# A change to a kernel

A Trainium2 kernel in Tile for eight cores. Each change is traced through the code before it is run; then its result is given, and at the end why.

## The inputs

From the reference program:

~~~python
kernel_name = 'mk_adj_resnorm_d4_adj_r2_6e0825'
~~~

The reference program's inputs, by name, type and shape, before any split over the cores:

~~~text
x: bfloat16 [8, 1024, 64]
adj: bfloat16 [1024, 1024]
L0_gnn_H: bfloat16 [1024, 64]
L0_gnn_W: bfloat16 [64, 64]
L0_gnn_W_ind: bfloat16 [64, 64]
L0_gnn_a_node: bfloat16 [64]
L0_gnn_a_gn: bfloat16 [64]
L0_gnn_a_ge: bfloat16 [64]
L0_gnn_fcW: bfloat16 [64, 128]
L0_gnn_fcb: bfloat16 [128]
L0_gnn_av: bfloat16 [128]
L1_gnn_Wh: bfloat16 [8, 64, 128]
L1_gnn_bh: bfloat16 [8, 128]
L1_gnn_W_out: bfloat16 [1024, 64]
L1_gnn_b_out: bfloat16 [64]
L2_gnn_intervention_value: bfloat16 [1, 64]
L2_gnn_W1: bfloat16 [64, 128]
L2_gnn_b1: bfloat16 [64]
L2_gnn_W2: bfloat16 [64, 64]
L2_gnn_b2: bfloat16 [64]
L3_gnn_W: bfloat16 [64, 64]
L3_gnn_a: bfloat16 [128]
~~~

## The kernel

This version passes the check below. Parts that the changes do not touch are left out, as marked.

~~~python
import numpy as np
import ml_dtypes
import concourse.bass as bass
import concourse.tile as tile
from concourse import mybir
F32 = mybir.dt.float32
BF = mybir.dt.bfloat16
ACT = mybir.ActivationFunctionType
ALU = mybir.AluOpType
AX = mybir.AxisListType
_N_CORES = 8
_GROUPS = [list(range(8))]
_SLOTS = 12
_NEG = -1.0e30
def input_shard_spec():
    return {"x": (("core_a", "core_b", "hbm"), None, None)}
def _windows():
    w = (1.0 + np.arange(1024)) ** -0.5
    w = w / w.mean()
    p = np.clip(0.00390625 * w[:, None] * w[None, :], 0.0, 1.0)
    np.fill_diagonal(p, 1.0)
    pg = np.stack([1.0 - np.prod(1.0 - p[g * 64:(g + 1) * 64], axis=0) for g in range(16)])
# ... lines 23 to 34 left out
    off = np.concatenate([[0], np.cumsum(nb)]) * 128
    return ([int(v) for v in nb], [int(v) for v in nbg], lo.tolist(), wid.tolist(),
            [int(v) for v in top], [int(v) for v in off[:-1]], int(off[-1]))
_NB, _NBG, _LO, _WID, _TOP, _OFF, _SLT = _windows()
_WMAX = max(128, max(max(w) for w in _WID[:4]))
_OKN = 651
_ALL = 127.5
def _constants():
    idx = np.arange(128)
    tri = np.tile(np.triu(np.ones((64, 64), np.float32)), (2, 1))
# ... lines 45 to 49 left out
    iota = np.tile(np.arange(256, dtype=np.float32), (128, 1))
# ... lines 51 to 55 left out
    for k, v in parts.items():
        offs[k] = (n, n + v.shape[1])
        cols.append(v)
        n += v.shape[1]
    return np.ascontiguousarray(np.concatenate(cols, 1)), offs
def kernel(tc, ins, outs):
    _emit(tc, ins, outs, None)
def _emit(tc, ins, outs, dbg):
    nc = tc.nc
    V, S, G, T = nc.vector, nc.scalar, nc.gpsimd, nc.tensor
    def mm(out, lhsT, rhs, start=True, stop=True):
        return T.matmul(out, lhsT, rhs, start=start, stop=stop, skip_group_check=True)
    from contextlib import ExitStack
    with ExitStack() as ctx:
        cp = ctx.enter_context(tc.sbuf_pool(name="consts", bufs=1))
        wp = ctx.enter_context(tc.sbuf_pool(name="work", bufs=1))
        rp = ctx.enter_context(tc.sbuf_pool(name="rot", bufs=2))
        pp = ctx.enter_context(tc.psum_pool(name="psum", bufs=1))
        def pa(name):
            return pp.tile([128, 1024], F32, name=name, tag="A", bufs=2)
        def pb(shape, name, dt=F32):
            return pp.tile(shape, dt, name=name, tag="B", bufs=3)
        def pc_(shape, name, dt=F32):
            return pp.tile(shape, dt, name=name, tag="C", bufs=1)
        home = {}
        def sb(shape, name, dt=BF, tag=None, pool=wp):
            tag = tag or name
            return home.setdefault(tag, pool).tile(shape, dt, name=name, tag=tag)
        def cb(shape, name, dt=BF, tag=None):
            return sb(shape, name, dt, tag, cp)
        S.preload_act_table_set("exp_and_others")
        cnp, coff = _constants()
        cst_d = nc.inline_tensor(cnp.astype(ml_dtypes.bfloat16), name="kconst")
        cst = cb([128, cnp.shape[1]], "cst")
        def cc(k, p0=0, p1=128):
            a, b = coff[k]
            return cst[p0:p1, a:b]
        def load(shape, name, src, eng=None, dt=BF):
            t_ = cb(shape, name, dt)
            (eng or nc.sync).dma_start(out=t_[:], in_=src)
            return t_
        col = lambda k: ins[k][:].rearrange("(p o) -> p o", o=1)
        row = lambda k: ins[k][:].rearrange("(o f) -> o f", o=1).to_broadcast([128, 64])
# ... lines 99 to 122 left out
        lod = nc.inline_tensor(np.tile(np.concatenate([np.array(_LO, np.float32).T.reshape(-1),
# ... lines 124 to 130 left out
        adjT = cb([128, 8, 1024], "adjT")
        QQ = cb([128, 8, 2, 8, 64], "QQ")
        for mt in range(8):
            nc.sync.dma_start_transpose(out=adjT[:, mt, :], in_=ins["adj"][:, mt * 128:(mt + 1) * 128])
        rep_d = nc.inline_tensor(np.tile(np.eye(64), (1, 8)).astype(ml_dtypes.bfloat16), name="krep")
        for hf in range(2):
            r = slice(64 - hf * 64, 128 - hf * 64)
            nc.sync.dma_start(out=QQ[r, :, hf, :, :].rearrange("p t h j -> p t (h j)"),
                              in_=rep_d[:, :][:, None, :].to_broadcast([64, 8, 512]))
        bo = load([128, 64], "bo", row("L1_gnn_b_out"), nc.gpsimd)
        iv = load([64, 1], "iv", ins["L2_gnn_intervention_value"][0, :].rearrange("(p o) -> p o", o=1), nc.gpsimd)
        W1 = load([64, 128], "W1", ins["L2_gnn_W1"][:, :], nc.gpsimd)
        W2 = cb([64, 2, 64], "W2")
        nc.gpsimd.dma_start(out=W2[:, 0, :], in_=ins["L2_gnn_W2"][:, :])
        b1 = cb([128, 1], "b1")
        nc.gpsimd.dma_start(out=b1[0:64, :], in_=col("L2_gnn_b1"))
        nc.gpsimd.dma_start(out=b1[64:128, :], in_=col("L2_gnn_b1"))
        b2 = load([64, 1], "b2", col("L2_gnn_b2"), nc.gpsimd)
        b2B = load([128, 64], "b2B", row("L2_gnn_b2"), nc.gpsimd)
        W3 = load([64, 64], "W3", ins["L3_gnn_W"][:, :], nc.gpsimd)
        a3 = load([64, 2], "a3", ins["L3_gnn_a"][:].rearrange("(o p) -> p o", p=64), nc.gpsimd)
        ones = cb([128, 128], "ones")
        G.memset(ones[:], 1.0)
        okt = cb([128, _OKN], "okt")
        okn = [0]
        def okay(src, op, val, eng=None):
            sh = list(src.shape)
            n = int(np.prod(sh[1:]))
            o = okt[0:sh[0], okn[0]:okn[0] + n]
            if len(sh) == 3:
                o = o.rearrange("p (a b) -> p a b", a=sh[1])
            elif len(sh) == 4:
                o = o.rearrange("p (a b c) -> p a b c", a=sh[1], b=sh[2])
            (eng or G).tensor_scalar(o, src, val, None, op)
            okn[0] += n
        navc = cb([128, 1], "navc")
        V.tensor_scalar(navc[:], fca[:, 1:2], -1.0, None, ALU.mult)
        fcbf = cb([128, 1], "fcbf", F32)
        V.tensor_copy(fcbf[:], fca[:, 0:1])
        pidx4 = cb([128, 1], "pidx4", F32)
        V.tensor_scalar(pidx4[:], cc("pidx"), 4.0, None, ALU.add)
        eps = cb([128, 1], "eps", F32)
        V.memset(eps[:], 1e-5)
        def layernorm(pre, outs_, parts=2, ordered=False):
            n = 8 // parts
            for i in range(parts):
                c = slice(i * n, i * n + n)
                st = rp.tile([128, n, 6], F32, name="ln_st", tag="ln_st")
                ag = rp.tile([128, n, 2], F32, name="ln_ag", tag="ln_ag")
                for t in range(n):
                    V.bn_stats(st[:, t, :], pre[:, i * n + t, :])
                for t in range(n):
                    V.bn_aggr(ag[:, t, :], st[:, t, :])
                lnv = rp.tile([128, n], F32, name="ln_ln", tag="ln_ln")
                with tc.issue_after(rstd_i.ins) if ordered and i else ExitStack():
                    S.activation(lnv[:], ag[:, :, 1], ACT.Ln, bias=eps[:])
                rstd = rp.tile([128, n], F32, name="ln_rstd", tag="ln_rstd")
                rstd_i = S.activation(rstd[:], lnv[:], ACT.Exp, scale=-0.5)
                cent = rp.tile([128, n, 64], F32, name="ln_cent", tag="ln_cent")
                V.tensor_tensor(cent[:], pre[:, c, :], ag[:, :, 0:1].to_broadcast([128, n, 64]), ALU.subtract)
                for eng, o in outs_:
                    eng.tensor_tensor(o[:, c, :], cent[:], rstd[:, :, None].to_broadcast([128, n, 64]), ALU.mult)
        ps = pb([64, 1024], "ps_xT", BF)
        for t in range(8):
            T.transpose(ps[:, t * 128:(t + 1) * 128], xn[:, t, :], I128)
        xT = cb([64, 1024], "xT")
        S.activation(xT[:], ps[:], ACT.Copy)
        maskN = cb([128, 8, 2, 64], "maskN")
        V.tensor_scalar(maskN[:, :, 0, :], Hn[:], 0.0, None, ALU.is_gt)
        V.tensor_copy(maskN[:, :, 1, :], maskN[:, :, 0, :])
        ps = pb([128, 512], "ps_mT", BF)
        for t in range(8):
            T.transpose(ps[(t // 4) * 64:(t // 4) * 64 + 64, (t % 4) * 128:(t % 4) * 128 + 128], maskN[:, t, 0, :], I128)
        maskP = cb([128, 512], "maskP")
        V.tensor_copy(maskP[:], ps[:])
        ps = pb([64, 64], "ps_wt", BF)
        T.transpose(ps[:], Wx[:, 0:64], I64)
        WT = cb([64, 64], "WT")
        V.tensor_copy(WT[:], ps[:])
        ps = pb([64, 2], "ps_wa")
        mm(ps[:], WT[:], avec[:])
        V.tensor_copy(Wx[:, 64:66], ps[:])
        bg = tc.high_priority(-4000)
        bg.__enter__()
        pct = pc_([128, 8, 16], "ps_cnt")
        for t in range(8):
            for mt in range(8):
                mm(pct[:, mt, t * 2:t * 2 + 2], adjN[:, t, mt * 128:(mt + 1) * 128], cc("half"))
        mem = sb([128, 8, 16], "mem")
        V.tensor_scalar(mem[:], pct[:], 1.0, None, ALU.min)
        prk_ = pc_([128, 8, 16], "ps_rank")
        for mt in range(8):
            mm(prk_[:, mt, :], cc("triu"), mem[:, mt, :], start=mt == 0, stop=False)
        for mt in range(7):
            mm(prk_[:, mt + 1:8, :], ones[:], mem[:, mt:mt + 1, :].to_broadcast([128, 7 - mt, 16]), start=False)
        key = sb([128, 8, 16], "rkey", F32)
        V.tensor_tensor(key[:], prk_[:], mem[:], ALU.mult)
        V.tensor_tensor(key[:], key[:], lot[:, 0:128].rearrange("p (a g) -> p a g", g=16), ALU.subtract)
        kl = sb([128, 8, 8, 2], "kl")
        V.tensor_copy(kl[:].rearrange("p t m g -> p m t g"), key[:].rearrange("p m (t g) -> p m t g", g=2))
        iotaW = cb([128, _WMAX, 16], "iotaW")
        G.tensor_copy(iotaW[:], cc("iota")[:, 1:_WMAX + 1][:, :, None].to_broadcast([128, _WMAX, 16]))
        LN = cb([128, 2, _SLT], "LN")
        negc = cb([128, 1], "negc", F32)
        V.memset(negc[:], _NEG)
        for t in range(8):
            for hf in range(2):
# ... lines 238 to 242 left out
        def selectors(t):
            W = max(_WID[t])
            if t < 4:
# ... lines 246 to 250 left out
                Sel[t] = [[sel[:, 0:_WID[t][mt], 2 * mt + hf] for hf in range(2)] for mt in range(8)]
                return
            sel = cb([128, sum(_WID[t]), 2], f"sel{t}")
            sl = []
            o = 0
            for mt in range(8):
                W = _WID[t][mt]
# ... lines 258 to 276 left out
        we = sb([128, 8], "we", F32)
        S.activation(we[:].rearrange("p (a t) -> p a t", a=2), sl0[:], ACT.Exp)
        hN = cb([128, 8, 65], "hN")
        S.activation(hN[:].rearrange("p (a t) f -> p a t f", a=2)[:, :, :, 0:64], phv[:, :, :, 0:64], ACT.Copy)
# ... lines 281 to 290 left out
        for hf in range(2):
            r = slice(hf * 64, hf * 64 + 64)
            mm(pcum[r, :], tri[r, :], maskP[r, :])
        rden = sb([128, 1], "rden", F32)
# ... lines 295 to 298 left out
        ex = sb([128, 64], "ex", F32)
        S.activation(ex[:], aggn[:, 1, :], ACT.Exp)
        yN = cb([128, 8, 65], "yN")
        S.activation(yN[:, :, 0:64], psy[:], ACT.Copy)
        G.memset(yN[:, :, 64:65], 1.0)
        keyP = cb([128, 512], "keyP")
        V.tensor_tensor(keyP[:], pcum[:], maskP[:], ALU.mult)
        V.tensor_scalar(ex[:], ex[:], 1.0, -1.0, ALU.min, ALU.add)
        heN = sb([128, 64], "heN")
        V.tensor_tensor(heN[:], ex[:], aggn[:, 1, :], ALU.max)
# ... lines 309 to 320 left out
        t1 = sb([128, 128], "t1")
        S.activation(t1[:], pst[:], ACT.Tanh, bias=fcbf[:])
        OHs = cb([128, 4, 512], "OHs")
        for k in range(3):
# ... lines 325 to 327 left out
        wb = gw[:, 1:2]
        S.activation(wb, pse[:], ACT.Exp)
        pcn = pa("ps_cumN")
        pcnv = pcn[:].rearrange("p (a c) -> p a c", a=2)[:, :, 0:256].rearrange("p a (t e) -> p a t e", t=4)
        for t in range(8):
            r = slice((t // 4) * 64, (t // 4) * 64 + 64)
            mm(pcnv[:, t // 4, t % 4, :], maskP[r, (t % 4) * 128:(t % 4) * 128 + 128], tri[r, :])
        keyN = cb([128, 8, 66], "keyN")
        V.tensor_tensor(keyN[:, :, 0:64].rearrange("p (a t) e -> p a t e", a=2), pcnv,
                        maskN[:, :, 0, :].rearrange("p (a t) e -> p a t e", a=2), ALU.mult)
        rem = sb([128, 8], "rem")
        V.tensor_scalar(rem[:].rearrange("p (a t) -> p a t", a=2), pcnv[:, :, :, 63], 3.0, 0.0, ALU.subtract, ALU.max)
        pbs = pb([128, 8], "ps_base")
        mm(pbs[:], cc("tris"), rem[:])
# ... lines 342 to 371 left out
        bg.__enter__()
        g1, g2 = tc.issue_after(dve_gate.ins), tc.issue_after(pe_gate.ins)
        g1.__enter__()
        g2.__enter__()
# ... lines 376 to 383 left out
        V.tensor_tensor(W0[:], WhT[:, :, None, :].to_broadcast([128, 8, 2, 64]),
                        WhT[:, :, 63:64, None].to_broadcast([128, 8, 2, 64]), ALU.subtract)
        Wb = sb([128, 8, 2, 64], "Wb", BF, "G2")
        V.tensor_copy(Wb[:], W0[:])
# ... lines 388 to 401 left out
        B2 = cb([128, 8, 64], "B2")
        S.activation(B2[:], ps[:], ACT.Copy, scale=0.01)
        def gather(out, t, lhs, bk, swap=False):
            started = set()
            for mt in range(8):
                W = _WID[t][mt]
                for hf in range(2):
                    lo = _LO[2 * t + hf][mt]
                    x0, x1_ = max(lo, bk * 512), min(lo + W, bk * 512 + 512)
                    if x0 < x1_:
                        o = (64 - hf * 64) if swap else hf * 64
                        mm(out[o:o + 64, x0 - bk * 512:x1_ - bk * 512], lhs(mt, hf),
                           Sel[t][mt][hf][:, x0 - lo:x1_ - lo], start=hf not in started, stop=False)
                        started.add(hf)
        def neg(t):
            for bk in range((_NB[t] + 3) // 4):
                pn = pc_([128, 512], "ps_N")
                gather(pn, t, lambda mt, hf: adjT[:, mt, t * 128 + hf * 64:t * 128 + hf * 64 + 64], bk, True)
                for hf in range(2):
                    r = slice(64 - hf * 64, 128 - hf * 64)
                    n = min(_TOP[2 * t + hf] - bk * 512, 512)
                    o = _OFF[t] + bk * 512
                    if n > 0:
                        S.activation(LN[r, hf, o:o + n], pn[r, 0:n], ACT.Identity, scale=-_NEG, bias=negc[r, :])
        for t in (0, 1, 4, 5):
            neg(t)
# ... lines 428 to 433 left out
        for hf in range(2):
            r = slice(hf * 64, hf * 64 + 64)
            mm(plv[:, hf, :, 0:3], I128, hN[:, hf * 4:hf * 4 + 4, 64:65].to_broadcast([128, 4, 3]), stop=False)
            for t in range(4):
                mm(plv[:, hf, t, 3:4], OHn[:, :, hf * 4 + t], hN[:, hf * 4 + t, 64:65], start=False, stop=False)
        for t in range(4):
            for k in range(4):
                for hf in range(2):
                    r = slice(hf * 64, hf * 64 + 64)
                    mm(pgw[:, hf, t, k, :], OHs[r, k, t * 128:(t + 1) * 128], gw[r, :], start=False)
        betaf = sb([128, 8, 4], "betaf", F32)
        beta = sb([128, 8, 4], "beta")
        S.activation(betaf[:].rearrange("p (a t) k -> p a t k", a=2), plv, ACT.Tanh, scale=0.5)
        V.tensor_scalar(beta[:], betaf[:], 0.5, 0.5, ALU.mult, ALU.add)
        U = cb([128, 8, 65, 4], "U")
# ... lines 449 to 452 left out
        for t2 in range(4):
            pD = pa("ps_D")
            pDv = pD[:].rearrange("p (a b k f) -> p a b k f", a=2, b=2, k=4)
            for a in range(2):
                t = t2 * 2 + a
                r = slice((t // 4) * 64, (t // 4) * 64 + 64)
                mm(pDv[:, a, 0, 0:3, :], I128, hN[:, t:t + 1, 0:64].to_broadcast([128, 3, 64]), stop=False)
                mm(pDv[:, a, 0, 3, :], OHn[:, :, t], hN[:, t, 0:64], start=False, stop=False)
                for k in range(4):
                    mm(pDv[:, a, :, k, :], OHs[r, k, (t % 4) * 128:(t % 4) * 128 + 128],
                       aggn[r, :, :].rearrange("p a f -> p (a f)"), start=False)
            tq = slice(t2 * 2, t2 * 2 + 2)
            DA = rp.tile([128, 2, 2, 64, 4], BF, name="DA", tag="P", bufs=3)
            after = tc.issue_after(E_i[t2 - 2].ins) if t2 >= 2 else ExitStack()
            with after:
                S.activation(DA[:].rearrange("p a b f k -> p (a b) k f"), pDv.rearrange("p a b k f -> p (a b) k f"),
                             ACT.Copy)
            z = rp.tile([128, 2, 64, 4], BF, name="z", tag="z")
            V.tensor_tensor(z[:], DA[:, :, 0], beta[:, tq, None, :].to_broadcast([128, 2, 64, 4]), ALU.mult)
            V.tensor_tensor(z[:], z[:], DA[:, :, 1], ALU.add)
            E = rp.tile([128, 2, 64, 4], BF, name="E", tag="E")
# ... lines 474 to 538 left out
            pre = sb([128, 8, 64], "pre", F32, "pre")
            pre_gate = V.tensor_tensor(pre[:], pm[:], q0[:], ALU.add)
            return pre, pre_gate, q0_i
        pre, pre_gate, q0_i = pair_attention(pair, True)
# ... lines 543 to 555 left out
        def turn(a):
            for t in range(a * 4, a * 4 + 4):
                for hf in range(2):
                    r = slice(hf * 64, hf * 64 + 64)
                    g = T.transpose(ps[r, t, :], xa[r, t, :], eye[r, hf * 64:hf * 64 + 64])
            V.tensor_copy(xaX[:, a * 4:a * 4 + 4, :], ps[:, a * 4:a * 4 + 4, :])
            return g
        def query(t):
# ... lines 564 to 568 left out
            prod = rp.tile([128, 8, 64], BF, name="prod", tag="prod")
# ... lines 570 to 578 left out
        def keys(t):
            keys_x(t)
            keys_v(t)
        def keys_x(t):
            for bk in range((_NB[t] + 3) // 4):
                px = pc_([128, 512], "ps_x")
                gather(px, t, lambda mt, hf: xa[:, mt, :], bk)
                for hf in range(2):
                    r = slice(hf * 64, hf * 64 + 64)
                    n = min(_TOP[2 * t + hf] - bk * 512, 512)
                    o = _OFF[t] + bk * 512
                    if n > 0:
                        V.tensor_copy(LN[r, hf, o:o + n], px[r, 0:n])
        def keys_v(t):
            lst = [(b, hf) for b in range(_NB[t]) for hf in range(2) if b < _NBG[2 * t + hf]]
            for c in range(0, len(lst), 8):
                part = lst[c:c + 8]
                pv = pb([128, 8, 64], "ps_V")
                for i, (b, hf) in enumerate(part):
                    mm(pv[:, i, :], LN[:, hf, _OFF[t] + b * 128:_OFF[t] + (b + 1) * 128], eye[:, hf * 64:hf * 64 + 64])
                o = (_OFF[t] // 128) * 2 + c
                g = V.tensor_copy(Vs[:].rearrange("p b a f -> p (b a) f")[:, o:o + len(part), :], pv[:, 0:len(part), :])
            return g
# ... lines 602 to 618 left out
        def scores(t, u):
            pS = pa("ps_S")
            for i, (hf, b) in enumerate(u):
                q = slice(_OFF[t] + b * 128, _OFF[t] + (b + 1) * 128)
                mm(pS[:, i * 512:(i + 1) * 512], LN[:, hf, q], QQ[:, t, hf, :, :].rearrange("p h j -> p (h j)"))
            P = rp.tile([128, 1024], BF, name="P", tag="P", bufs=3)
            n = len(u) * 512
            S.activation(P[:, 0:n], pS[:, 0:n], ACT.Exp)
            return P
        def values(t, u, last, P):
            first = t not in pU
            if first:
                pU[t] = pb([128, 4, 2, 64], "ps_U")
            for i, (hf, b) in enumerate(u):
                for hp in range(4):
                    mm(pU[t][:, hp, hf, :], P[:, i * 512 + hp * 128:i * 512 + hp * 128 + 128],
                       Vs[:, _OFF[t] // 128 + b, hf, :], start=first and i == 0 and hp == 0, stop=False)
        def hidden(t):
            pu = pU.pop(t)
            V.reciprocal(rhA[:, t], pu[:, :, :, 63])
            un = rp.tile([128, 4, 2, 64], BF, name="un", tag="z")
            V.tensor_tensor(un[:], pu[:], rhA[:, t, :, :, None].to_broadcast([128, 4, 2, 64]), ALU.mult)
            pt = pb([128, 512], "ps_uT", BF)
            for hp in range(4):
                T.transpose(pt[:, hp * 128:hp * 128 + 128], un[:, hp, :, :].rearrange("p a f -> p (a f)"), I128)
            ut = rp.tile([128, 8, 64], BF, name="ut", tag="E")
            V.tensor_copy(ut[:].rearrange("p h j -> p (h j)"), pt[:])
            return t, ut
        def hidden2(t, ut):
# ... lines 648 to 653 left out
            R = rp.tile([128, 8, 2, 64], BF, name="R", tag="R", bufs=2)
# ... lines 655 to 666 left out
        HK = cb([66, 1024], "HK", BF, "OHn")
        HQ = cb([66, 1024], "HQ", BF, "OHp")
        G.memset(V2[:, :, 64:65], 1.0)
        G.memset(HK[64:66, :], 1.0)
        def out_prologue(t0, t1):
# ... lines 672 to 677 left out
            hx = rp.tile([128, n, 66], BF, name="hx", tag="prod")
# ... lines 679 to 687 left out
        def out_scores(nh, m2):
            pS = pa("ps_S2")
            cols = slice(nh * 512, nh * 512 + 512)
            for i in range(2):
                mt = 2 * m2 + i
                mm(pS[:, i * 512:i * 512 + 512], HK[:, mt * 128:(mt + 1) * 128], HQ[:, cols], stop=False)
                mm(pS[:, i * 512:i * 512 + 512], I128, negT[:, mt, cols], start=False)
            P = rp.tile([128, 2, 512], BF, name="P", tag="P", bufs=3)
            S.activation(P[:].rearrange("p a b -> p (a b)"), pS[:], ACT.Exp)
            return nh, m2, P
        pO = {}
        def out_values(nh, m2, P):
            if nh not in pO:
                pO[nh] = pb([128, 4, 65], "ps_O")
            for i in range(2):
                mt = 2 * m2 + i
                for t in range(4):
                    mm(pO[nh][:, t, :], P[:, i, t * 128:(t + 1) * 128], V2[:, mt, :],
                       start=m2 == 0 and i == 0 and t == 0, stop=mt == 7)
        def keep_warm(n):
            pw = pc_([128, 512], "ps_warm")
            for _ in range(n):
                mm(pw[:], I128, adjT[:, 0, 0:512])
# ... lines 711 to 713 left out
        def out_finish(a):
            c = slice(a * 4, a * 4 + 4)
            V.reciprocal(ro[:, c], pO[a][:, :, 64])
            V.tensor_tensor(oo[:, c, :], pO[a][:, :, 0:64], ro[:, c, None].to_broadcast([128, 4, 64]), ALU.mult)
            V.scalar_tensor_tensor(oo[:, c, :], oo[:, c, :], 0.01, oo[:, c, :], ALU.mult, ALU.max)
            V.tensor_tensor(pre1[:, c, :], oo[:, c, :], x1[:, c, :], ALU.add)
# ... lines 720 to 723 left out
        def finish_hidden():
            hidden2(*hid)
            for at, a, b in ((4, 0, 4), (6, 4, 7), (7, 7, 8)):
                if hid[0] == at:
                    out_prologue(a, b)
        for i, (t, u, last) in enumerate(units):
            P = scores(t, u)
# ... lines 731 to 765 left out
        with tc.issue_after(xa_gate.ins), tc.issue_after(xx_gate.ins):
# ... lines 767 to 803 left out
            V.tensor_copy(wa3[:], ps[:, 0:128])
        with tc.high_priority(-200), tc.issue_after(xa_gate.ins):
            kw = sb([128, 8, 16], "kw", F32, "pd_")
            G.tensor_tensor(kw[:], key[:], lot[:, 128:256].rearrange("p (a g) -> p a g", g=16), ALU.subtract)
            okay(kw[:], ALU.is_le, 0.0)
            km = sb([128, 8, 16], "km", F32, "ps_")
            G.tensor_tensor(km[:], key[:], mem[:], ALU.mult)
            G.tensor_tensor(km[:], km[:], mem[:], ALU.subtract)
            okay(km[:], ALU.is_ge, 0.0)
            okay(we[:], ALU.is_lt, 1e25)
# ... lines 814 to 830 left out
        def fill(n):
            for _ in range(n):
                mm(pbin[:, 192:508], I128, adjT[:, 0, 0:316], start=False, stop=False)
        def binary(i0, i1):
            for i in range(i0, i1):
                dd = Db[i // 8][:, (i % 8) * 128:(i % 8 + 1) * 128]
                mm(pbin[:, 0:128], dd, dd, start=i == 0, stop=i == 63)
        binary(0, 24)
        for t in range(8):
            for h2 in range(4):
                for hf in range(2):
                    o = 128 + t * 8 + h2 * 2 + hf
                    mm(pbin[:, o:o + 1], QQ[:, t, hf, 2 * h2:2 * h2 + 2, :].rearrange("p h j -> p (h j)"),
                       eye[:, hf * 64 + 63:hf * 64 + 64], start=False, stop=False)
        pre = pre1
        x2 = cb([128, 8, 64], "x2", F32)
        xb2 = cb([128, 8, 64], "xb2")
        layernorm(pre[:], [(V, xb2[:]), (G, x2[:])])
        if dbg is not None and "x2" in dbg:
            nc.sync.dma_start(out=dbg["x2"][:, :].rearrange("(t p) f -> p t f", p=128), in_=x2[:])
        x2c_i, v_i = [None], [None]
        def layer2(x2, xb2):
# ... lines 853 to 857 left out
            for step in range(3):
                ph = [pb([128, 256], "ps_h2") for _ in range(2)]
                u = rp.tile([128, 2, 2, 2, 64], BF, name="u", tag="z")
                def gathered(tiles, c, first=False, last=False):
                    for i, mt in enumerate(tiles):
                        for hf in range(2):
                            st = first if isinstance(first, bool) else first[hf]
                            mm(ph[c][hf * 64:hf * 64 + 64, :], u[:, (mt % 4) // 2, mt // 4, mt % 2, :],
                               adjT[:, mt, hf * 512 + c * 256:hf * 512 + c * 256 + 256],
                               start=st and i == 0, stop=last and i == len(tiles) - 1)
                def rectified(c):
                    hT[c] = rp.tile([128, 256], BF, name="hT", tag="E")
                    S.activation(hT[c][:], ph[c][:], ACT.Relu, bias=(b1f if step == 0 else b1e)[:])
                if step == 0:
                    pua = pa("ps_u")
                    pu = [pua[:, k * 512:k * 512 + 256].rearrange("p (t f) -> p t f", t=4) for k in range(2)]
                    for a in range(2):
                        cols = slice(a * 512, a * 512 + 512)
                        own = slice(a * 64, a * 64 + 64)
                        for t in range(a * 4, a * 4 + 4):
                            for k in range(1 + a):
                                T.transpose(ps[k * 64:k * 64 + 64, t * 128:(t + 1) * 128], xb2[:, t, :], I128)
                        fill((3, 3)[a])
                        rows = slice(0, 64 + 64 * a)
                        V.tensor_copy(vT[rows, cols], ps[rows, cols])
                        if a == 0:
# ... lines 884 to 892 left out
                        for c in range(2):
                            gathered(range(a * 4, a * 4 + 4), c, (False, a == 0), a == 1)
                            if a == 1:
                                rectified(c)
                else:
                    hs = list(hT)
                    for q in range(2):
                        pua = pa("ps_u")
                        for t in range(2):
                            for k in range(2):
                                r = slice(k * 64, k * 64 + 64)
                                mm(pua[:, k * 512 + t * 64:k * 512 + t * 64 + 64], hs[q][r, t * 128:t * 128 + 128],
                                   L2M[r, 1, :])
                        V.tensor_tensor(u[:, q], pua[:].rearrange("p (k c) -> p k c", k=2)[:, :, 0:128].rearrange(
                            "p k (t f) -> p k t f", t=2), uc[:, None, None, :].to_broadcast([128, 2, 2, 64]), ALU.add)
                        for k in range(2):
                            r = slice(k * 64, k * 64 + 64)
                            mm(ph[q][r, :], L2M[r, 0, :], hs[q][r, :], start=q == 0, stop=False)
                        for c in range(2):
                            gathered([q * 2, q * 2 + 4, q * 2 + 1, q * 2 + 5], c, q == 0 and c == 1, q == 1)
                            if q == 1:
                                rectified(c)
            pvs = [pb([128, 4, 64], "ps_v") for _ in range(2)]
            for q in range(2):
                for t in range(2):
                    for k in range(2):
                        r = slice(k * 64, k * 64 + 64)
                        v_i[0] = mm(pvs[k][:, q * 2 + t, :], hT[q][r, t * 128:t * 128 + 128], L2T[r, 2, :])
            pre = sb([128, 8, 64], "pre2", F32, "pre")
            for a in range(2):
                V.tensor_tensor(pre[:, a * 4:a * 4 + 4, :], pvs[a][:], x2c[:, a * 4:a * 4 + 4, :], ALU.add)
            return pre
        pre = layer2(x2, xb2)
        adjP = negT
        with tc.high_priority(-200), tc.issue_after(x2c_i[0].ins):
            for mt in (1, 3, 0, 2, 4, 5, 6, 7):
                G.tensor_copy(adjP[:, mt, :].rearrange("m (t p) -> m t p", t=8),
                              adjT[:, mt, :].rearrange("m (p t) -> m t p", t=8))
        with tc.issue_after(v_i[0].ins):
            binary(24, 64)
        bin_ = sb([128, 128], "bin_", F32, "pd_")
        with tc.high_priority(-100):
            V.tensor_tensor(bin_[:], pbin[:, 0:128], I128, ALU.mult)
            okay(bin_[:], ALU.is_le, 0.0)
        xb3 = cb([128, 8, 64], "xb3", BF, "maskP")
        layernorm(pre[:], [(V, xb3[:])])
        if dbg is not None and "x3" in dbg:
            d3 = sb([128, 8, 64], "d3", F32, "fc")
            V.tensor_copy(d3[:], xb3[:])
# ... lines 942 to 950 left out
        for a in range(2):
            c = slice(a * 512, a * 512 + 512)
            for t in range(a * 4, a * 4 + 4):
                T.transpose(ps[:, t * 128:(t + 1) * 128], xb3[:, t, :], I128)
# ... lines 955 to 959 left out
            if a == 0:
                S.activation(R3v[:, 0:64, :], pe1v[:, 0:64, :], ACT.Exp, scale=0.8)
            fill((0, 0)[a])
        E2 = sb([128, 8], "E2", F32)
        S.activation(E2[:].rearrange("p (a t) -> p a t", a=2), pwv[:, :, :, 64], ACT.Exp)
        S.activation(R3v[:, 64:128, :], pe1v[:, 64:128, :], ACT.Exp, scale=0.8)
        F2 = sb([128, 8], "F2", F32)
        S.activation(F2[:].rearrange("p (a t) -> p a t", a=2), pwv[:, :, :, 64], ACT.Exp, scale=0.2)
        nF2 = sb([128, 8], "nF2", F32)
        V.tensor_scalar(nF2[:], F2[:], -1.0, None, ALU.mult)
        e12 = sb([128, 2, 4, 2], "e12", F32)
        S.activation(e12[:], pwv[:, :, :, 64:66], ACT.Square)
        okay(e12[:], ALU.is_lt, 900.0)
        with tc.high_priority(-400):
            okay(rhA[:].rearrange("p t a b -> p t (a b)"), ALU.is_lt, 1e31)
            okay(rhA[:].rearrange("p t a b -> p t (a b)"), ALU.is_gt, 1e-30)
# ... lines 976 to 984 left out
        FW = sb([128, 8, 65], "FW", BF, "keyN")
# ... lines 986 to 990 left out
        x3r = sb([128, 8, 64], "x3r", F32, "fd")
        with tc.high_priority(-60):
            S.activation(x3r[:], px[:], ACT.Copy)
        pO = [pb([128, 4, 65], "ps_O3") for _ in range(2)]
# ... lines 995 to 997 left out
        for mt in (1, 3, 5, 7):
            Ps[mt] = sb([128, 1024], f"P3_{mt}", BF, {1: "pairT", 3: "R2", 5: "G1", 7: "G2"}[mt])
            S.activation(Ps[mt][:], R3[:], ACT.Relu, scale=E2[:, mt:mt + 1], bias=nF2[:, mt:mt + 1])
            if split[mt] is G:
                G.tensor_tensor(Ps[mt][:], Ps[mt][:], adjP[:, mt, :], ALU.mult)
        opened = []
        def linear(tiles):
            for m in tiles:
                for t in range(8):
                    mm(pO[t // 4][:, t % 4, :], adjP[:, m, t * 128:(t + 1) * 128], FW[:, m, :],
                       start=not opened and t % 4 == 0, stop=False)
                opened.append(m)
        linear([1, 3])
        for i, mt in enumerate(order):
            if mt not in split:
                Ps[mt] = rp.tile([128, 1024], BF, name="P3", tag="R" if mt == 6 else "P", bufs=2 if mt == 6 else 3)
                V.tensor_scalar(Ps[mt][:], R3[:], E2[:, mt:mt + 1], F2[:, mt:mt + 1], ALU.mult, ALU.max)
            if split.get(mt) is not G:
                V.tensor_tensor(Ps[mt][:], Ps[mt][:], adjP[:, mt, :], ALU.mult)
            P3v = Ps[mt][:].rearrange("m (t p) -> m t p", t=8)
            for t in range(8):
                mm(pO[t // 4][:, t % 4, :], P3v[:, t, :], Wh3[:, mt, :], start=False, stop=i == 7)
            linear(([5], [7], [], [], [], [], [], [])[i])
        assert okn[0] == _OKN, okn
        spare = sb([128, 1], "spare")
        S.activation(spare[:], pbin[:, 192:193], ACT.Copy)
        oks = sb([128, 1], "oks", F32)
        S.activation(okt[:], okt[:], ACT.Copy, accum_out=oks[:])
        okl = sb([128, 9], "okl")
        G.tensor_scalar(okl[:, 8:9], oks[:], _OKN - 0.5, None, ALU.is_gt)
        r3 = sb([128, 8], "r3", F32)
        o3 = sb([128, 8, 64], "o3", F32, "fa")
        for a in range(2):
            V.reciprocal(r3[:, a * 4:a * 4 + 4], pO[a][:, :, 64])
        V.tensor_scalar(okl[:, 0:8], r3[:], 1e20, None, ALU.is_lt)
        if dbg is not None and "ok" in dbg:
            nc.sync.dma_start(out=dbg["ok"][:, :], in_=okt[:])
        okm = sb([128, 1], "okm")
        V.tensor_reduce(okm[:], okl[:], axis=AX.X, op=ALU.min)
        pok = pbin[:, 511:512]
        mm(pok, ones[:], okm[:])
        bad = sb([128, 1], "bad", mybir.dt.int32)
        V.tensor_scalar(bad[:], pok, _ALL, None, ALU.is_lt)
        pre3 = sb([128, 8, 64], "pre3", F32, "Vs")
        e3 = sb([128, 8, 64], "e3", F32, "fb")
        q3 = sb([128, 8, 64], "q3", F32, "fc")
        for a in range(2):
            c = slice(a * 4, a * 4 + 4)
            V.tensor_tensor(o3[:, c, :], pO[a][:, :, 0:64], r3[:, c, None].to_broadcast([128, 4, 64]), ALU.mult)
            S.activation(e3[:, c, :], o3[:, c, :], ACT.Exp)
            V.scalar_tensor_tensor(q3[:, c, :], o3[:, c, :], 0.0, x3r[:, c, :], ALU.max, ALU.add)
            V.scalar_tensor_tensor(pre3[:, c, :], e3[:, c, :], 1.0, q3[:, c, :], ALU.min, ALU.add)
        def slow():
            def gat_rows(KT, hN_, D, nt, An):
                pS = pa("ps_gs")
                for c in range(2):
                    mm(pS[:, c * 512:c * 512 + 512], KT[:, nt * 128:nt * 128 + 128], KT[:, c * 512:c * 512 + 512])
                sc = sb([128, 1024], "gs_s", F32, "sel0")
                V.tensor_tensor(sc[:], pS[:], An[:, nt, :], ALU.mult)
                zz = sb([128, 1024], "gs_z", BF, "sel2")
                V.tensor_scalar(zz[:], sc[:], 0.0, -1e16, ALU.is_equal, ALU.mult)
                V.tensor_tensor(sc[:], sc[:], zz[:], ALU.add)
                return attend(sc, [hN_[:, mt, 0:D] for mt in range(8)], D)
            def attend(sc, vals, D):
                mx = sb([128, 1], "gs_m", F32)
                V.reduce_max(mx[:], sc[:], axis=AX.X)
                V.tensor_scalar(mx[:], mx[:], -1.0, None, ALU.mult)
                den = sb([128, 1], "gs_d", F32)
                Pf = rp.tile([128, 1024], BF, name="Pf", tag="P", bufs=3)
                S.activation(Pf[:], sc[:], ACT.Exp, bias=mx[:], accum_out=den[:])
                pt = pb([128, 1024], "ps_gT", BF)
                for mt in range(8):
                    T.transpose(pt[:, mt * 128:mt * 128 + 128], Pf[:, mt * 128:mt * 128 + 128], I128)
                PT = rp.tile([128, 1024], BF, name="PT", tag="P", bufs=3)
                V.tensor_copy(PT[:], pt[:])
                pn = pb([128, 128], "ps_gn")
                for mt in range(8):
                    mm(pn[:, 0:D], PT[:, mt * 128:mt * 128 + 128], vals[mt], start=mt == 0, stop=mt == 7)
                rd = sb([128, 1], "gs_r", F32)
                V.reciprocal(rd[:], den[:])
                return pn, rd
            def turned(tiles, name, tag, n=64):
                pt = pb([n, 1024], "ps_tu", BF)
                for t in range(8):
                    T.transpose(pt[:, t * 128:t * 128 + 128], tiles[t], I128)
                o = cb([n, 1024], name, BF, tag)
                V.tensor_copy(o[:], pt[:])
                return o
            def elu(dst, src, tmp):
                V.tensor_scalar(tmp, src, 0.0, None, ALU.min)
                S.activation(tmp, tmp, ACT.Exp)
                V.tensor_scalar(dst, src, 0.0, None, ALU.max)
                V.scalar_tensor_tensor(dst, tmp, -1.0, dst, ALU.add, ALU.add)
            def masked(dst, sc, mk, neg_, tmp):
                V.tensor_scalar(tmp, mk, 1.0, neg_, ALU.subtract, ALU.mult)
                V.tensor_tensor(dst, sc, mk, ALU.mult)
                V.tensor_tensor(dst, dst, tmp, ALU.add)
            def rows_of(view):
                An = cb([128, 8, 1024], "An", BF, "adjN")
                for t in range(8):
                    pt = pb([128, 1024], "ps_An", BF)
                    for mt in range(8):
                        T.transpose(pt[:, mt * 128:mt * 128 + 128], view(t, mt), I128)
                    V.tensor_copy(An[:, t, :], pt[:])
                return An
            An = rows_of(lambda t, mt: adjT[:, mt, t * 128:t * 128 + 128])
            xTs = turned([xn[:, t, :] for t in range(8)], "xTs", "xT")
# ... lines 1105 to 1120 left out
            den = sb([128, 1], "gs_d", F32)
            S.activation(tm[:], sl[:], ACT.Exp, bias=mx[0:64], accum_out=den[0:64])
            rd = sb([128, 1], "gs_r", F32)
            V.reciprocal(rd[0:64], den[0:64])
# ... lines 1125 to 1129 left out
            alT = rp.tile([128, 8, 64], BF, name="s_alT", tag="z")
# ... lines 1131 to 1142 left out
            for t in range(8):
                mm(pg_[:], alT[:, t, :], hs[:, t, 0:64], start=t == 0, stop=t == 7)
            ag = sb([64, 64], "s_ag")
            V.tensor_copy(ag[:], pg_[:])
            agf = sb([64, 64], "s_agf", F32, "gej")
            V.tensor_copy(agf[:], pg_[:])
# ... lines 1149 to 1152 left out
            V.tensor_copy(heb[:, 0, :], hef[:])
            V.tensor_copy(heb[:, 1, :], ag[:])
            pt = pb([64, 3, 128], "ps_sT", BF)
            T.transpose(pt[:, 0, 0:64], heb[:, 0, :], I64)
# ... lines 1157 to 1163 left out
            ts = sb([128, 64], "s_ts", BF, "heT")
            S.activation(ts[:], pp_[:, 0, :], ACT.Tanh, bias=fcbf[:])
            avB = sb([128, 128], "s_avB", BF, "t1")
            V.tensor_copy(avB[:], fca[:, 1:2].to_broadcast([128, 128]))
# ... lines 1168 to 1172 left out
            for e0 in range(0, 64, 16):
                pS = pa("ps_sB")
                for e in range(16):
                    ec = sb([64, 128], "s_ec", BF, "heb")
                    V.tensor_copy(ec[:], eye[0:64, e0 + e:e0 + e + 1].to_broadcast([64, 128]))
                    mm(pS[:, e * 64:e * 64 + 64], ec[:], ag[:])
                V.tensor_copy(agB[:, e0:e0 + 16, :].rearrange("p e f -> p (e f)"), pS[:])
            gs = sb([128, 8, 64], "s_g", F32, "fa")
            for t in range(8):
# ... lines 1182 to 1187 left out
                den = sb([128, 1], "gs_d", F32)
                S.activation(lc[:], lc[:], ACT.Exp, bias=mx[:], accum_out=den[:])
                rd = sb([128, 1], "gs_r", F32)
                V.reciprocal(rd[:], den[:])
                V.tensor_scalar(lc[:], lc[:], rd[:], None, ALU.mult)
                S.activation(lt[:], sg[:, 1, :], ACT.Tanh, scale=0.5, bias=hg[:, t:t + 1])
                V.tensor_scalar(lt[:], lt[:], 0.5, 0.5, ALU.mult, ALU.add)
                for c in range(4):
                    es = slice(c * 16, c * 16 + 16)
                    dm = sb([128, 2, 16, 64], "s_d", F32, "LN")
                    d, m = dm[:, 0], dm[:, 1]
                    V.tensor_tensor(d, hs[:, t:t + 1, 0:64].to_broadcast([128, 16, 64]), agB[:, es, :], ALU.subtract)
                    V.tensor_tensor(d, d, lt[:, es, None].to_broadcast([128, 16, 64]), ALU.mult)
                    V.tensor_tensor(d, d, agB[:, es, :], ALU.add)
# ... lines 1202 to 1205 left out
                    if c == 0:
                        V.tensor_copy(gs[:, t, :], gp[:])
                    else:
                        V.tensor_tensor(gs[:, t, :], gs[:, t, :], gp[:], ALU.add)
            ys = cb([128, 8, 65], "s_y", BF, "U")
# ... lines 1211 to 1215 left out
            prs = rp.tile([128, 8, 2, 64], BF, name="s_pair", tag="E")
# ... lines 1217 to 1227 left out
            xas = cb([128, 8, 64], "s_xa", BF, "xa")
            layernorm(pre_s[:], [(V, xas[:]), (G, x1s[:])])
            xT1 = turned([xas[:, t, :] for t in range(8)], "s_xT1", "xT")
            hacc = sb([128, 8, 64], "s_hacc", F32, "fa")
            V.memset(hacc[:], 0.0)
            with tc.For_i(0, 8, 1) as h:
                whs = sb([64, 128], "s_wh", BF, "t1")
                V.tensor_copy(whs[:], Wh[:, bass.ds(h, 1), :].rearrange("p o d -> p (o d)"))
# ... lines 1236 to 1268 left out
            hTo = turned([hbs[:, t, :] for t in range(8)], "s_hTo", "xT")
            pre_s = sb([128, 8, 64], "s_pre1", F32, "pre")
            for nt in range(8):
                pn, rd = gat_rows(hTo, hbs, 64, nt, An)
# ... lines 1273 to 1277 left out
            xb2s = cb([128, 8, 64], "s_xb2", BF, "xb2")
            layernorm(pre_s[:], [(V, xb2s[:]), (G, x2s[:])])
            pre_s = layer2(x2s, xb2s)
            xb3s = cb([128, 8, 64], "s_xb3", BF, "maskP")
            layernorm(pre_s[:], [(V, xb3s[:])])
            xT3 = turned([xb3s[:, t, :] for t in range(8)], "s_xT3", "xT")
            An3 = rows_of(lambda t, mt: adjT[:, mt, :].rearrange("m (p t) -> m t p", t=8)[:, t, :])
            wa2 = sb([64, 128], "s_wa2", BF, "t1")
            V.tensor_copy(wa2[:], W3T[:, 64:65].to_broadcast([64, 128]))
            w3s = rp.tile([128, 8, 64], BF, name="s_w3", tag="z")
            pw_ = pb([128, 8, 64], "ps_s4")
            for t in range(8):
                mm(pw_[:, t, :], xT3[:, t * 128:t * 128 + 128], W3T[:, 0:64])
            V.tensor_copy(w3s[:], pw_[:])
            x3v_ = xT3[:].rearrange("f (p t) -> f t p", t=8)
            pe_ = pb([128, 8], "ps_s5")
            px_ = pb([128, 8, 64], "ps_s6", BF)
            for t in range(8):
                mm(pe_[:, t:t + 1], x3v_[:, t, :], W3T[:, 65:66])
                T.transpose(px_[:, t, :], x3v_[:, t, :], I64)
            e1s = sb([128, 8], "s_e1", F32)
            V.tensor_copy(e1s[:], pe_[:])
            x3s = sb([128, 8, 64], "s_x3", F32, "fd")
            V.tensor_copy(x3s[:], px_[:])
            oS = sb([128, 8, 64], "s_o3", F32, "fa")
            for t in range(8):
                pS = pa("ps_s7")
                for c in range(2):
                    mm(pS[:, c * 512:c * 512 + 512], wa2[:], xT3[:, c * 512:c * 512 + 512])
                sc = sb([128, 1024], "s_sc3", F32, "sel0")
                V.tensor_scalar(sc[:], pS[:], e1s[:, t:t + 1], None, ALU.add)
                V.scalar_tensor_tensor(sc[:], sc[:], 0.2, sc[:], ALU.mult, ALU.max)
                m3 = sb([128, 1024], "s_m3", BF, "sel2")
                V.tensor_scalar(m3[:], An3[:, t, :], 0.0, None, ALU.is_gt)
                tm3 = sb([128, 1024], "s_tm3", F32, "LN")
                masked(sc[:], sc[:], m3[:], 9e15, tm3[:])
                pn, rd = attend(sc, [w3s[:, mt, :] for mt in range(8)], 64)
                V.tensor_scalar(oS[:, t, :], pn[:, 0:64], rd[:], None, ALU.mult)
            es_ = sb([128, 8, 64], "s_es", F32, "fb")
            elu(oS[:], oS[:], es_[:])
            V.tensor_tensor(pre3[:], oS[:], x3s[:], ALU.add)
        redo = nc.values_load(bad[0:1, 0:1], min_val=0, max_val=1)
        xo = cb([128, 512], "xo")
        with tc.If(redo > 0, preferred_fallthrough_block=False) as arm:
            slow()
            layernorm(pre3[:], [(V, xo[:].rearrange("p (t f) -> p t f", t=8))], ordered=True)
        with arm.Else():
            layernorm(pre3[:], [(V, xo[:].rearrange("p (t f) -> p t f", t=8))], ordered=True)
        if dbg is not None:
            nc.sync.dma_start(out=dbg["o"][:, :].rearrange("(p t) f -> p (t f)", p=128), in_=xo[:])
            return
        ov = outs[0][:, :, :].rearrange("r (p t) f -> p r (t f)", p=128)
        ev = [QQ[:, 2 * i:2 * i + 2].rearrange("p t a h j -> p (t a h j)").rearrange("p (r f) -> p r f", r=8)
              for i in range(2)]
        with tc.collective(replica_groups=_GROUPS, shared_outs=ev, sems=2) as cl:
            for i in range(2):
                cl.remote_dma_broadcast_einops(ev[i], xo[:, i * 256:i * 256 + 256], remote_sem=cl.sems[i],
                                               repeat="R p f -> S p R f")
            for i in range(2):
                cl.wait_inc(cl.sems[i], 16, acquire=[ev[i]])
        for i in range(2):
            nc.sync.dma_start(out=ov[:, :, i * 256:i * 256 + 256], in_=ev[i])
~~~

## The check

Each version is built for the chip and then run in the instruction-level simulator with its race detector on. The run must end, and the outputs must be finite and agree with the reference within bounds. A version can fail by a data race, a semaphore race, a deadlock, NaN or inf, wrong values, a read of memory that it has not written, or a refusal by the build. The simulator fills memory that was never written with NaN and refuses most reads of bytes that still belong to an earlier tile. Tile gives a tile its slot at its first write; tiles of one tag take their slots in the order in which the code first writes them, while other ready work may be reordered; a deadlock over slots is found when the kernel is built.

## Change 1, to the kernel above

~~~diff
--- before.py
+++ after.py
@@ -173,23 +173,29 @@
         V.memset(eps[:], 1e-5)
         def layernorm(pre, outs_, parts=2, ordered=False):
             n = 8 // parts
+            last = None
             for i in range(parts):
-                c = slice(i * n, i * n + n)
-                st = rp.tile([128, n, 6], F32, name="ln_st", tag="ln_st")
-                ag = rp.tile([128, n, 2], F32, name="ln_ag", tag="ln_ag")
-                for t in range(n):
-                    V.bn_stats(st[:, t, :], pre[:, i * n + t, :])
-                for t in range(n):
-                    V.bn_aggr(ag[:, t, :], st[:, t, :])
-                lnv = rp.tile([128, n], F32, name="ln_ln", tag="ln_ln")
-                with tc.issue_after(rstd_i.ins) if ordered and i else ExitStack():
-                    S.activation(lnv[:], ag[:, :, 1], ACT.Ln, bias=eps[:])
-                rstd = rp.tile([128, n], F32, name="ln_rstd", tag="ln_rstd")
-                rstd_i = S.activation(rstd[:], lnv[:], ACT.Exp, scale=-0.5)
-                cent = rp.tile([128, n, 64], F32, name="ln_cent", tag="ln_cent")
-                V.tensor_tensor(cent[:], pre[:, c, :], ag[:, :, 0:1].to_broadcast([128, n, 64]), ALU.subtract)
-                for eng, o in outs_:
-                    eng.tensor_tensor(o[:, c, :], cent[:], rstd[:, :, None].to_broadcast([128, n, 64]), ALU.mult)
+                cent, rstd, last = centred(pre, i * n, n, last if ordered else None)
+                scaled(cent, rstd, i * n, n, outs_)
+        def centred(pre, t0, n, after=None):
+            c = slice(t0, t0 + n)
+            st = rp.tile([128, n, 6], F32, name="ln_st", tag="ln_st")
+            ag = rp.tile([128, n, 2], F32, name="ln_ag", tag="ln_ag")
+            for t in range(n):
+                V.bn_stats(st[:, t, :], pre[:, t0 + t, :])
+            for t in range(n):
+                V.bn_aggr(ag[:, t, :], st[:, t, :])
+            lnv = rp.tile([128, n], F32, name="ln_ln", tag="ln_ln")
+            with tc.issue_after(after.ins) if after is not None else ExitStack():
+                S.activation(lnv[:], ag[:, :, 1], ACT.Ln, bias=eps[:])
+            rstd = rp.tile([128, n], F32, name="ln_rstd", tag="ln_rstd")
+            last = S.activation(rstd[:], lnv[:], ACT.Exp, scale=-0.5)
+            cent = rp.tile([128, n, 64], F32, name="ln_cent", tag="ln_cent")
+            V.tensor_tensor(cent[:], pre[:, c, :], ag[:, :, 0:1].to_broadcast([128, n, 64]), ALU.subtract)
+            return cent, rstd, last
+        def scaled(cent, rstd, t0, n, outs_):
+            for eng, o in outs_:
+                eng.tensor_tensor(o[:, t0:t0 + n, :], cent[:], rstd[:, :, None].to_broadcast([128, n, 64]), ALU.mult)
         ps = pb([64, 1024], "ps_xT", BF)
         for t in range(8):
             T.transpose(ps[:, t * 128:(t + 1) * 128], xn[:, t, :], I128)
@@ -1047,6 +1053,8 @@
             S.activation(e3[:, c, :], o3[:, c, :], ACT.Exp)
             V.scalar_tensor_tensor(q3[:, c, :], o3[:, c, :], 0.0, x3r[:, c, :], ALU.max, ALU.add)
             V.scalar_tensor_tensor(pre3[:, c, :], e3[:, c, :], 1.0, q3[:, c, :], ALU.min, ALU.add)
+            if a == 0:
+                ready = centred(pre3[:], 0, 4)
         def slow():
             def gat_rows(KT, hN_, D, nt, An):
                 pS = pa("ps_gs")
@@ -1322,7 +1330,10 @@
             slow()
             layernorm(pre3[:], [(V, xo[:].rearrange("p (t f) -> p t f", t=8))], ordered=True)
         with arm.Else():
-            layernorm(pre3[:], [(V, xo[:].rearrange("p (t f) -> p t f", t=8))], ordered=True)
+            xv = [(V, xo[:].rearrange("p (t f) -> p t f", t=8))]
+            scaled(ready[0], ready[1], 0, 4, xv)
+            rest = centred(pre3[:], 4, 4)
+            scaled(rest[0], rest[1], 4, 4, xv)
         if dbg is not None:
             nc.sync.dma_start(out=dbg["o"][:, :].rearrange("(p t) f -> p (t f)", p=128), in_=xo[:])
             return
~~~

### Trace

1. The hunks.
- Hunk 1 splits `layernorm` into `centred` (tags `ln_st`, `ln_ag`, `ln_ln`, `ln_rstd`, `ln_cent` in pool `rp`, two slots each) and `scaled` (the final multiplies).
- Hunk 2 calls `ready = centred(pre3[:], 0, 4)` after the a = 0 half of `pre3` is written, before the `If`.
- Hunk 3 replaces the Else arm's `layernorm` with `scaled(ready[0], ready[1], 0, 4, xv)`, then `centred(pre3[:], 4, 4)` and `scaled(rest[0], rest[1], 4, 4, xv)`.
- No tag, PSUM bank, shape or explicit semaphore is added.

2. Hunk 1 for an ordinary call, `layernorm(pre[:], [(V, xb2[:]), (G, x2[:])])`. n = 4. Trip i = 0: `centred(pre, 0, 4, None)` has c = 0:4, and bn_stats reads `pre[:, t0 + t, :]` for 0 to 3, as `i * n + t` did. Trip i = 1: t0 = 4, tiles 4 to 7, c = 4:8. `scaled` writes `o[:, t0:t0 + n, :]`, that is 0:4 and 4:8. The same order of instructions is emitted: stats, aggregates, Ln, Exp, subtract, multiplies. Values are unchanged.

3. Do the ordered calls keep their edge? Formerly Ln of part 1 was issued after Exp of part 0. Now `last` is None at i = 0, and `last if ordered else None` passes the Exp of part 0 at i = 1. `after.ins` is read from that same kind of return value. The edge is the same. `if after is not None else ExitStack()` is a valid context either way.

4. Are the names bound in time? `centred` and `scaled` are defined directly after `layernorm` in `_emit`, before any printed call of `layernorm`. `ready` is bound at a = 0, and the Else arm reads it later in the same function. `rstd_i` is no longer read in the printed code. Printed later lines do not rebind `centred`, `scaled` or `ready`; the inner `c`, `st`, `ag` are locals of `centred`. A rebinding in left-out lines cannot be excluded, but nothing printed suggests one.

5. Hunk 2, data. At a = 0, `V.scalar_tensor_tensor(pre3[:, c, :], e3[:, c, :], 1.0, q3[:, c, :], ALU.min, ALU.add)` with c = 0:4 writes all of tiles 0 to 3. `centred(pre3[:], 0, 4)` reads `pre[:, 0..3, :]` and `pre[:, 0:4, :]` only. Nothing of the half 4:8, still unwritten then, is read. The writer and the bn_stats are both on VectorE; the Trainium skill's page on the Vector engine warns that a same-engine read after write needs a semaphore. Tile tracks that dependency through the tile's accesses and emits the wait. Closed.

6. Hunk 2, engines. bn_stats to bn_aggr on V, Ln and Exp on S, subtract on V: all SBUF operands, all [128, ...] from partition 0, so no quadrant mismatch. The neighbours on S are Exp of e3 a = 0 and Exp of e3 a = 1; an Ln now stands among them. Any table load that this may need is placed at the build, so it does not change values. On V the neighbours are the a = 0 and a = 1 passes; `pre3[:, 4:8]` is disjoint from what `centred` reads.

7. Hunk 2, slots before the `If`. The previous user is `layernorm(pre[:], [(V, xb3[:])])`, whose tiles have their last readers before this point. `ready` therefore obtains one slot of each `ln_` tag. `ln_st`, `ln_ag` and `ln_ln` have no reader after the subtract and the Exp, so they are released before the branch. Only `ln_rstd` and `ln_cent` of `ready` stay live, since `scaled(ready[0], ready[1], ...)` reads them in the Else arm.

8. Suspicion: the slow arm comes earlier in the code than the Else arm. It calls `layernorm` for `xas`, `xb2s`, `xb3s`, and then once for `xo`: 4 calls, 8 tiles of each `ln_` tag. The release of `ready`'s `ln_cent` and `ln_rstd` follows the Else arm. Can the slow arm need that slot? If so, the build has a cycle: the If arm waits for a release that comes after it.

9. Count the live tiles in the slow arm. Slots: two per tag, one held by `ready`, one free. Part 0 of `xas` takes the free slot for rstd and cent; V and G multiply from it; both tiles then have no reader. Part 1 needs another slot. If slots come from whichever is free, it takes the slot that part 0 gives back. Tile's scheduler allocates from a free pool and otherwise emits a wait condition, so part 1 waits for the multiplies of part 0, which depend on nothing from part 1. Middle trip (`xb2s` part 1) and last (`xo` part 1) are the same. If slots instead rotated strictly, part 1 of `xas` would land on `ready`'s slot and the build would find a deadlock. The free-pool reading leaves one slot working as a single buffer, without a cycle.

10. Does the single buffer form a cycle with the ordered edge? In the last slow `layernorm`, Ln of part 1 is issued after Exp of part 0. Exp of part 1 writes `ln_rstd` and needs V's multiply of part 0, which needs Exp of part 0 and cent of part 0. All of these precede it. No cycle.

11. Could the slow arm overwrite `ready` while it is held? The slot is owned until the release after all accessors, including the one in the Else arm. Slow's other tags ("P", "z", "E", "fa", "LN", "sel0") are not `ln_` tags. Closed.

12. Slow arm values. `V.tensor_tensor(pre3[:], oS[:], x3s[:], ALU.add)` rewrites all eight tiles and the full `layernorm(pre3[:], ...)` follows; `ready` is not used there, so a stale centre cannot reach `xo`. The write to `pre3` comes after `ready`'s reads, which Tile orders.

13. Else arm values. `xv` is a list of one pair `(V, xo view)`. `scaled(..., 0, 4, xv)` writes tiles 0 to 3, and `rest` covers 4 to 7. `xo` is full before the broadcast reads columns 0:256 and 256:512. The dropped `ordered` edge does not matter: only one Ln/Exp pair remains in the arm. `rest` takes the second slot of rstd and cent, which is free in this arm as well.

14. Synchronisation across the branch. V in the Else arm reads rstd that S wrote before the `If`. Tile emits a wait wherever the needed tick is ahead of what V has observed. This is an ordinary cross-engine read, so nothing is left unordered.

15. Weighing. The arithmetic, shapes and names hold. The riskiest new access is `scaled(ready[0], ready[1], 0, 4, xv)`, which keeps one of two `ln_cent` and `ln_rstd` slots over the slow arm. It closes because `layernorm` finishes each part with `scaled(cent, rstd, i * n, n, outs_)` before the next part begins, so one free slot is enough. The remaining doubt is a slot deadlock at build if the allocation rotated. The forecast is a pass.

Verdict before the run: it passes the check (chance of passing: 69 in 100).

### Result

The version passed the check.

## Why change 1 passed

A near version deadlocked:

~~~text
concourse.bass_interp.DeadlockException: Deadlock detected!
Tile q0_4209 (needed by I-4210, InstTensorScalarPtr from kernel.py::542) is waiting for a slot of tag 'fb' of pool 'work' (bufs=1); all of that tag's slots are held by e3_3095.
Tile s_hacc_4264 (needed by I-4265, InstMemset from kernel.py::1240) is waiting for a slot of tag 'fa' of pool 'work' (bufs=1); all of that tag's slots are held by pm_4211.
If the tiles on a line above must be live at the same time, raise bufs= for their tag or give some of them another tag.
[cut]
~~~

From that version to this one:

~~~diff
--- before.py
+++ after.py
@@ -1053,6 +1053,6 @@
             S.activation(e3[:, c, :], o3[:, c, :], ACT.Exp)
             V.scalar_tensor_tensor(q3[:, c, :], o3[:, c, :], 0.0, x3r[:, c, :], ALU.max, ALU.add)
+            V.scalar_tensor_tensor(pre3[:, c, :], e3[:, c, :], 1.0, q3[:, c, :], ALU.min, ALU.add)
             if a == 0:
-                V.scalar_tensor_tensor(pre3[:, c, :], e3[:, c, :], 1.0, q3[:, c, :], ALU.min, ALU.add)
                 ready = centred(pre3[:], 0, 4)
         def slow():
@@ -1333,5 +1333,4 @@
             xv = [(V, xo[:].rearrange("p (t f) -> p t f", t=8))]
             scaled(ready[0], ready[1], 0, 4, xv)
-            V.scalar_tensor_tensor(pre3[:, 4:8, :], e3[:, 4:8, :], 1.0, q3[:, 4:8, :], ALU.min, ALU.add)
             rest = centred(pre3[:], 4, 4)
             scaled(rest[0], rest[1], 4, 4, xv)
~~~

The change moves the first half of the last layernorm ahead of the `If`, so it could break by letting a tile live across the slow arm while the slow arm itself must take that tile's slot. Two kinds of tile matter.

The first is `e3` (tag "fb"), in the one-slot pool `work`. In the passing version `V.scalar_tensor_tensor(pre3[:, c, :], e3[:, c, :], 1.0, q3[:, c, :], ALU.min, ALU.add)` runs for both halves before the branch, so their last readers precede it. The near version kept the second half's line in the Else arm, `e3[:, 4:8, :]`. Its message says a tile `q0` of the slow arm waits for tag 'fb', all held by `e3`: the release follows a read in the later arm. The line on 'fa' names `pm_4211` as holder; likely it follows from the first wait.

The second is the held `ready[0]` and `ready[1]`, read only in the Else arm. They sit in `rp`, which has `bufs=2`, so one slot of `ln_cent` and `ln_rstd` stays free. Each slow-arm `layernorm` runs `scaled(cent, rstd, i * n, n, outs_)` before its next part, so one slot serves.

On a chip. No chip run of this version is shown, and a pass in the simulator leaves that open.

The trace in hindsight. The forecast was right. Steps 7 to 9 decided it: held tiles against the slots the slow arm needs. The pass settles the doubt in step 9 whether the second slot could be taken while `ready` holds the first.

Step 11 is incomplete rather than wrong: it lists "fa" as not an `ln_` tag, but never asks whether `e3` on "fb" outlives the branch; the near version broke on "fb". The printed loop over `range(2)` closes that.

Step 8's count holds: four calls, two parts each, eight tiles per tag. Step 9's free-pool reading was partly a reading of the allocator.

To carry over. When work is moved ahead of an `If` or left in one arm, list every tile written before the `If` and used in either arm, and check that both arms can still get a slot of each such tag, including one-slot tags shared under other names.
